# A change to a kernel

A Trainium2 kernel in Tile. Each change is traced through the code before it is run; then its result is given, and at the end why.

## The inputs

From the reference program:

~~~python
kernel_name = 'mk_decoder_postln_d4_seqx_r8_d4c26f'
~~~

The reference program's inputs, by name, type and shape:

~~~text
x: float32 [64, 64, 256]
ctx_2048: float32 [64, 64, 256]
mask_1xSxS2_ff0: float32 [1, 64, 64]
L0_attn_q_w: float32 [256, 256]
L0_attn_q_b: float32 [256]
L0_attn_k_w: float32 [16, 256]
L0_attn_k_b: float32 [16]
L0_attn_v_w: float32 [16, 256]
L0_attn_v_b: float32 [16]
L0_attn_o_w: float32 [256, 256]
L0_attn_o_b: float32 [256]
L0_ffn_wq_gate: int32 [704, 256]
L0_ffn_s_gate: float32 [704]
L0_ffn_wq_up: int32 [704, 256]
L0_ffn_s_up: float32 [704]
L0_ffn_wq_down: int32 [256, 704]
L0_ffn_s_down: float32 [256]
L1_attn_Wq: float32 [256, 2048]
L1_attn_bq: float32 [2048]
L1_attn_Wk: float32 [256, 128]
L1_attn_bk: float32 [128]
L1_attn_Wv: float32 [256, 128]
L1_attn_bv: float32 [128]
L1_attn_Wo: float32 [2048, 256]
L1_attn_bo: float32 [256]
L1_xattn_gamma: float32 []
L1_ffn_W_g: float32 [1024, 256]
L1_ffn_W_u: float32 [1024, 256]
L1_ffn_W_d: float32 [256, 1024]
L2_attn_w_qkv: float32 [768, 256]
L2_attn_w_swiglu: float32 [2048, 256]
L2_attn_w_out: float32 [256, 1024]
L2_xattn_w: float32 [256]
L2_xattn_u: float32 [256]
L2_ffn_weight: bfloat16 [256, 256]
L2_ffn_bias: bfloat16 [256]
L3_attn_Wq: float32 [256, 2048]
L3_attn_Wk: float32 [256, 2048]
L3_attn_Wv: float32 [256, 2048]
L3_attn_Wproj: float32 [2048, 256]
L3_attn_q_rms_w: float32 [128]
L3_attn_k_rms_w: float32 [128]
L3_attn_subln_w: float32 [128]
L3_xattn_Wq: float32 [256, 2048]
L3_xattn_bq: float32 [2048]
L3_xattn_Wk: float32 [256, 512]
L3_xattn_bk: float32 [512]
L3_xattn_Wv: float32 [256, 512]
L3_xattn_bv: float32 [512]
L3_xattn_Wo: float32 [2048, 256]
L3_xattn_qn_w: float32 [128]
L3_xattn_kn_w: float32 [128]
L3_ffn_w_fc: float32 [1024, 256]
L3_ffn_w_proj: float32 [256, 1024]
~~~

## The kernel

This version passes the check below. Parts that the changes do not touch are left out, as marked.

~~~python
import math
from contextlib import ExitStack
from types import SimpleNamespace
import concourse.bass as bass
import concourse.tile as tile
from concourse import bass_isa, mybir
from concourse.masks import make_identity
from concourse._compat import with_exitstack
F32 = mybir.dt.float32
BF16 = mybir.dt.bfloat16
FP8 = mybir.dt.float8e4
I32 = mybir.dt.int32
# ... lines 13 to 16 left out
P = 128
# ... lines 18 to 20 left out
NTOK = TG * P
# ... lines 22 to 26 left out
class Linear:
    def __init__(self, dec, shared):
# ... lines 29 to 33 left out
        dec.load(self.bias, dec.ins["l2_fb"].broadcast_to([P, D]))
# ... lines 35 to 38 left out
        nc.vector.tensor_scalar(self.wq, w, rws, None, ALU.mult, saturate=False)
        self.cols = dec.small(dec.n_groups, "xmax", bufs=1)
    def all_max(self, col, tag):
# ... lines 42 to 45 left out
        nc.vector.reciprocal(r, m)
        return m, r
    def largest(self, g):
        self.nc.vector.tensor_reduce(
            self.cols[:, g : g + 1], self.dec.X[g], AX.XY, ALU.max, apply_absolute_value=True
        )
# ... lines 52 to 58 left out
    def parts(self, g, pool, bank):
# ... lines 60 to 63 left out
        def quantized():
            st["xq"] = pool.tile([P, 2, NTOK], FP8, tag="xq8", name="xq8", bufs=1)
            for c in range(2):
                nc.vector.tensor_scalar(st["xq"][:, c, :], st["ps"][c], self.rxs, None, ALU.mult, saturate=False)
        def tiles(t0):
# ... lines 69 to 77 left out
            nc.vector.tensor_tensor(y, y, self.bias.unsqueeze(1).broadcast_to([P, 2, D]), ALU.add)
            nc.vector.tensor_tensor(x[:, t0 : t0 + 2, :], y, x[:, t0 : t0 + 2, :], ALU.add)
        ends = dec.normalized_parts(x, x)
        return [turn, quantized, lambda: tiles(0), lambda: tiles(2), *ends]
    def first(self, pool, bank, fill):
# ... lines 83 to 85 left out
        fill(5)
        self.scales()
        xq = pool.tile([P, 2, NTOK], FP8, tag="xq8", name="xq8", bufs=1)
# ... lines 89 to 114 left out
        fill(2)
        for t in range(TG):
            rows(t)
class ContextRows:
    def __init__(self, dec):
        self.dec = dec
        tiles = [(g, t) for g in range(dec.n_groups) for t in range(TG)][3::2][:14]
        self.dram = {}
        for g, t in tiles:
            for i in range(2):
                self.dram[g, t, i] = dec.tc.dram_tile([P, 512], F32, name=f"l3x_kv{i}_{g}_{t}")
        self.units = list(self.dram)
        self.tiles = set(tiles)
    def load(self):
        self.w = self.dec.keys_values_weight("l3x_wkv0")
    def fill(self, n, pool, tag, bufs, banks, copy):
        dec = self.dec
        while n and self.units:
            n -= 1
            g, t, i = self.units.pop(0)
            ps = dec.bank("kv", bufs=banks)
            for c in range(2):
                dec.nc.tensor.matmul(
                    ps, dec.CT[g][:, c, t * P : (t + 1) * P], self.w[:, i, c, :], start=c == 0, stop=c == 1
                )
            out = pool.tile([P, 512], F32, tag=tag, name="kv", bufs=bufs)
            copy(out, ps)
            dec.nc.sync.dma_start(out=self.dram[g, t, i], in_=out)
class L1Ffn:
    EPS = 1e-8
    def __init__(self, dec, shared):
        self.dec, self.nc, self.shared, self.state = dec, dec.nc, shared, {}
        self.ident = shared.tile([P, P], BF16, tag="ident", name="ident")
        self.nc.vector.tensor_copy(self.ident, dec.ident)
    def load(self):
# ... lines 150 to 154 left out
        for w, out, name in zip(self.raw, self.out, names):
            n = dec.ins[name].shape[1]
            dec.load(w.rearrange("p (c n) -> p c n", n=n), dec.ins[name].rearrange("(c p) n -> p c n", p=P))
            self.signs.append(out.rearrange("p (c n) -> p c n", n=n))
# ... lines 159 to 170 left out
    def quantize(self, g, pool=None):
# ... lines 172 to 177 left out
        def statistics():
            st["mv"], st["rstd"] = dec.mean_rstd(x, TG, self.EPS)
# ... lines 180 to 184 left out
        def scales():
            nc.vector.tensor_reduce(am, work, AX.X, ALU.max, apply_absolute_value=True)
            nc.vector.reciprocal(s, am)
# ... lines 188 to 196 left out
        halves = lambda f: [lambda: f(0), lambda: f(2)]
        return [statistics, *halves(normalize), scales, *halves(rounded), clipped]
    def turn(self, g, banks, row_banks, pool=None):
# ... lines 200 to 206 left out
        xt = pool.tile([P, 2, NTOK], BF16, tag="xt", name="xt")
        nc.scalar.copy(xt, ps)
        ps = flat(row_banks)
        for t in range(TG):
            nc.tensor.matmul(
                ps[:, t * P : (t + 1) * P], am[:, t : t + 1].broadcast_to([P, P]), dec.ident, start=True, stop=True
            )
        rows = pool.tile([P, NTOK], F32, tag="rows", name="rows")
        nc.scalar.copy(rows, ps)
        self.state[g] = xt, rows, am
class Decoder:
    def __init__(self, ctx, tc, ins, out):
        self.ctx, self.tc, self.nc = ctx, tc, tc.nc
        self.ins, self.out = ins, out
        self.n_groups = ins["x"].shape[0] // NTOK
        self.turn = 0
    def pool(self, ctx, name, bufs=2, **kw):
# ... lines 224 to 232 left out
    def small(self, n, tag, bufs=6):
# ... lines 234 to 239 left out
    def transpose4(self, in_blocks, name):
        ps = self.bank(name, tag="tr", bufs=2)
        for j, blk in enumerate(in_blocks):
            self.nc.tensor.transpose(ps[:, j * P : (j + 1) * P], blk, self.ident)
        return ps
    def transposed(self, src, pool, tag, bufs=None):
        xt = pool.tile([P, 2, NTOK], F32, tag=tag, name=tag, bufs=bufs)
# ... lines 247 to 250 left out
    def mean_rstd(self, src, n_tiles, eps):
        nc = self.nc
        n = src.shape[-1]
        parts = (n + 511) // 512
        st = self.smallp.tile([P, n_tiles, 6 * parts], F32, tag="bnst", name="bnst", bufs=4)
        mv = self.smallp.tile([P, n_tiles, 2], F32, tag="bnmv", name="bnmv", bufs=4)
        for t in range(n_tiles):
            for i in range(parts):
# ... lines 259 to 271 left out
    def normalized(self, out, z):
        for part in self.normalized_parts(out, z):
            part()
    def normalized_parts(self, out, z):
        nc, st = self.nc, {}
        def statistics():
            mv, rstd = self.mean_rstd(z, TG, 1e-5)
            st["mv"], st["rstd"] = mv, rstd
        def apply():
            nb = self.small(TG, "nmr", bufs=4)
            rstd = st["rstd"]
            nc.vector.scalar_tensor_tensor(nb, st["mv"][:, :, 0], -1.0, rstd, ALU.mult, ALU.mult)
            for t in range(TG):
                nc.scalar.activation(
                    out[:, t, :], z[:, t, :], AF.Identity, bias=nb[:, t : t + 1], scale=rstd[:, t : t + 1]
                )
        return [statistics, apply]
    def softmax_rows(self, p, scores, n, scale, sums):
# ... lines 290 to 294 left out
        for i in range(n):
            nc.scalar.activation(
# ... lines 297 to 301 left out
                accum_out=sums[:, i : i + 1],
            )
    def pipeline(self, items, stages):
        state = {}
# ... lines 306 to 313 left out
        return self.ring.tile([P, WCOLS], dtype, tag="w", name=name)
# ... lines 315 to 324 left out
    def spread(self, pool, name, n, dtype=F32):
        t = pool.tile([P, n], dtype, tag=name, name=name)
        self.load(t, self.ins[name].broadcast_to([P, n]))
# ... lines 328 to 330 left out
    def run(self, layers):
# ... lines 332 to 335 left out
        self.ring = self.pool(ctx, "ring", 8)
        self.X, self.CT, self.cns, self.l3_rows = [], [], [], []
        for g in range(self.n_groups):
            self.X.append(self.xpool.tile([P, TG, D], F32, tag=f"x{g}", name=f"x{g}"))
            self.CT.append(self.xpool.tile([P, 2, NTOK], F32, tag=f"ct{g}", name=f"ct{g}"))
# ... lines 341 to 345 left out
        steps = [
# ... lines 347 to 349 left out
        for n in layers:
            with ExitStack() as lctx:
                self.psum = self.pool(lctx, f"psum{n}", 2, space=PSUM, reuse_waits="tile")
                steps[n](lctx)
        for g in range(self.n_groups):
            for t in range(TG):
                at = g * NTOK + t * P
                nc.sync.dma_start(out=self.out[at : at + P, :], in_=self.X[g][:, t, :])
    def load_rows(self, g):
        if g < self.n_groups:
            self.load(self.X[g], self.ins["x"][g * NTOK : (g + 1) * NTOK, :].rearrange("(t p) d -> p t d", p=P))
    def load_context(self, g):
        rows = slice(g * NTOK, (g + 1) * NTOK)
# ... lines 363 to 365 left out
        self.cns.append(self.cn[:, g % 2])
        self.load(self.cns[g], self.ins["ctx"][rows, :].rearrange("(t p) d -> p t d", p=P))
    def constants(self):
# ... lines 369 to 371 left out
        def keep(t, pattern, base, mult, fill):
            nc.gpsimd.affine_select(
                out=t, in_=t, pattern=pattern, compare_op=ALU.is_ge, fill=fill, base=base, channel_multiplier=mult
# ... lines 375 to 381 left out
        self.same = new(P, "same")
# ... lines 383 to 415 left out
    def group_end(self, state, g, x, z, parts=1):
# ... lines 417 to 419 left out
        def apply(ts):
            if ts[0] == 0:
                nc.vector.scalar_tensor_tensor(nb, mv[:, :, 0], -1.0, rstd, ALU.mult, ALU.mult)
            for i in ts:
                nc.scalar.activation(
                    x[:, i, :], z[:, i, :], AF.Identity, bias=nb[:, i : i + 1], scale=rstd[:, i : i + 1]
                )
        n = TG // parts
        return [lambda i=i: apply(range(i * n, i * n + n)) for i in range(parts)]
    def channel_attention(self, state, p_tile, vt_tile, z_tile, s_banks, o_bank):
# ... lines 430 to 454 left out
        def divided(g, t):
            p, sm = state[g, t]
            nc.vector.reciprocal(sm, sm)
            vt = vt_tile()
            src = self.CT[g][:, :, t * P : (t + 1) * P].rearrange("p e (b s) -> p b e s", b=2)
            sums = sm.rearrange("p (b e) -> p b e", b=2)
            for b in range(2):
                nc.gpsimd.tensor_tensor(
                    vt[:, b], src[:, b], sums[:, b].unsqueeze(2).broadcast_to([P, 2, S]), ALU.mult
# ... lines 464 to 474 left out
        return scores, divided, values
# ... lines 476 to 485 left out
    def l0_attn(self, ctx):
# ... lines 487 to 489 left out
        wk = ctx.enter_context(self.tc.tile_pool(name="l0a", bufs=2, reuse_waits="tile"))
# ... lines 491 to 494 left out
        nc.vector.tensor_copy(mask, self.causal64.unsqueeze(1).broadcast_to([P, 4, S]))
# ... lines 496 to 501 left out
        wide = lambda a: a.unsqueeze(2).broadcast_to([P, 16, S])
        groups, state = {}, {}
        def prepare(g):
            xt = wk.tile([P, 2, NTOK], F32, tag="xt", name="xt", bufs=1)
            qT = wk.tile([P, 2, NTOK], F32, tag="qT", name="qT")
            kbd = wk.tile([P, 2, NTOK], F32, tag="kbd", name="kbd")
# ... lines 508 to 520 left out
            def keys_values():
# ... lines 522 to 536 left out
                nc.vector.tensor_tensor(v, psv, vb.unsqueeze(1).broadcast_to([P, TG, 16]), ALU.add)
# ... lines 538 to 540 left out
            def queries(h):
                if h == 0:
                    nc.gpsimd.tensor_tensor(xb, self.X[g], ob.unsqueeze(1).broadcast_to([P, TG, D]), ALU.add)
# ... lines 544 to 553 left out
        def scores(g, t):
# ... lines 555 to 572 left out
            nc.vector.tensor_tensor(s, s4, mx4.unsqueeze(3).broadcast_to([P, 4, 4, S]), ALU.subtract)
# ... lines 574 to 576 left out
        def probabilities(s):
# ... lines 578 to 580 left out
            nc.vector.reciprocal(sm, sm)
            nc.gpsimd.tensor_tensor(s3, s3, wide(sm), ALU.mult)
        def turned(s):
            pts = []
            for h in range(2):
# ... lines 586 to 590 left out
                pts.append(pt)
# ... lines 592 to 610 left out
        def ended(g, t, ps):
            xb, z = groups[g][3:]
            self.tile_sum(groups, g, t, z, ps[:, :D], xb[:, t, :])
            if t == TG - 1:
                ends.extend(self.group_end(groups, g, self.X[g], z, 2))
        ends = []
        tiles = [(g, t) for g in range(self.n_groups) for t in range(TG)]
# ... lines 618 to 629 left out
        E = mybir.EngineType
        with self.tc.manual_schedule(engines={E.PE, E.Activation, E.DVE, E.Pool, E.SP}):
            for part in prepare(0):
                part()
            parts = []
            for i in range(n + TG + 2):
                behind = ends.pop(0) if ends else None
                if 4 <= i <= n + 3:
                    ended(*tiles[i - 4], state.pop((i - 4, "ps")))
                if i < n:
                    g, t = tiles[i]
                    if t == 0 and g + 1 < self.n_groups:
                        parts = prepare(g + 1)
# ... lines 643 to 651 left out
                if parts:
                    parts.pop(0)()
# ... lines 654 to 658 left out
                if behind:
                    behind()
# ... lines 661 to 666 left out
            for part in ends:
                part()
    def l0_both(self, ctx):
# ... lines 670 to 672 left out
        wk = ctx.enter_context(self.tc.tile_pool(name="l0b", bufs=2, reuse_waits="tile"))
        ws = []
        for name, sc_name, n, parts in (
# ... lines 676 to 678 left out
        ):
# ... lines 680 to 682 left out
            r3 = raw[:, : parts * n].rearrange("p (c n) -> p c n", c=parts)
            w3 = raw.bitcast(F32)[:, : parts * n].rearrange("p (c n) -> p c n", c=parts)
            self.load(r3[:, :full, :], ins[name][: full * P, :].rearrange("(c p) n -> p c n", p=P))
            blocks = [(slice(0, P), c) for c in range(full)]
            if full < parts:
                rest = slice(0, ins[name].shape[0] - full * P)
                self.load(r3[rest, full, :], ins[name][full * P :, :])
                blocks.append((rest, full))
# ... lines 691 to 694 left out
            ws.append(w3)
        wg, wu, wd = ws
        state, ends = {}, []
        scores, divided, values = self.channel_attention(
# ... lines 699 to 705 left out
        def turn(g):
            xt = wk.tile([P, 2, NTOK], F32, tag="xt", name="xt")
# ... lines 708 to 713 left out
        def hidden(g, i):
# ... lines 715 to 720 left out
            h = wk.tile([P, NTOK], F32, tag="hid", name="hid", bufs=4)
# ... lines 722 to 724 left out
        def down(g, i):
            h, n = state.pop((g, "h", i))
            if i == 0:
                state[g, "acc"] = [
                    self.psum.tile([P, 2, D], F32, tag="acc", name="acc", bufs=2) for _ in range(2)
# ... lines 730 to 742 left out
        units = [(g, i) for g in range(self.n_groups) for i in range(HC)]
        at = {HC * (g - 1) + t - (1 if g == 1 else 2): (g, t) for g in range(1, self.n_groups) for t in range(TG)}
        self.l1_weights()
        E = mybir.EngineType
        with self.tc.manual_schedule(engines={E.PE, E.Activation, E.DVE, E.Pool}):
            turn(0)
            for u in range(-1, len(units) + 2):
                behind = ends.pop(0) if ends else None
                if 0 <= u < len(units):
                    hidden(*units[u])
                if behind:
                    behind()
                if u - 1 in at:
                    divided(*at[u - 1])
                if u in at:
                    scores(*at[u])
                if u >= 0 and (u + 1) % HC == 0 and (u + 1) // HC < self.n_groups:
# ... lines 760 to 768 left out
            for part in ends:
                part()
    def l1_weights(self):
# ... lines 772 to 778 left out
        for i in range(2):
            r = self.weight(f"l1_wo{i}").rearrange("p (h n) -> p h n", h=8)
            self.load(r, ins["l1_wo"][i * 8 * DH : (i + 1) * 8 * DH, :].rearrange("(h p) n -> p h n", p=P))
            raw.append(r.rearrange("p h n -> p n h"))
# ... lines 783 to 785 left out
    def l1_output_weight(self, first):
        nc = self.nc
        wo, half, raw = self.l1w[2:]
        if first:
            nc.vector.tensor_reduce(wo, raw[0], AX.X, ALU.add)
            nc.vector.tensor_copy(self.l1_ident, self.ident)
            nc.vector.tensor_copy(
                self.l1_mask.rearrange("p (t n) -> p t n", t=TG), self.same.unsqueeze(1).broadcast_to([P, TG, P])
# ... lines 794 to 797 left out
    def l1_turn(self, g, bank):
        nc, xt = self.nc, self.l1_xt[:, g % 2]
        for c, copy in enumerate((nc.vector.tensor_copy, nc.scalar.copy)):
# ... lines 801 to 804 left out
    def l1_attn(self, ctx):
        nc = self.nc
        DH = 128
        wk = ctx.enter_context(self.tc.tile_pool(name="l1a", bufs=2, reuse_waits="tile"))
# ... lines 809 to 812 left out
        state, ends = {}, []
        def ring(name):
            return self.bank(name, tag="tr", bufs=3)
        def keys_values(g):
            xt = self.l1_xt[:, g % 2]
            for name, w_, b_ in (("kT", wkk, bk), ("vT", wvv, bv)):
                t_ = wk.tile([P, NTOK], F32, tag=name, name=name)
# ... lines 820 to 841 left out
        def turned(g):
# ... lines 843 to 848 left out
            nc.vector.reciprocal(sm, sm)
            xb = wk.tile([P, TG, D], F32, tag="xb", name="xb", bufs=3)
            nc.gpsimd.tensor_tensor(xb, self.X[g], bo.unsqueeze(1).broadcast_to([P, TG, D]), ALU.add)
            state[g, "pt"] = pt, xb
        def values(g):
            pt, xb = state.pop((g, "pt"))
            _, sm, v = state.pop(g)
# ... lines 856 to 858 left out
            ot = wk.tile([P, NTOK], F32, tag="ot", name="ot")
            nc.scalar.copy(ot, ps)
            state[g, "o"] = ot, sm, xb
        def output(g):
            ot, sm, xb = state.pop((g, "o"))
            pss = []
            for t in range(TG):
                if t % 2 == 0:
                    pss.append(self.psum.tile([P, 2, D], F32, tag="acc", name="o", bufs=2))
                nc.tensor.matmul(pss[-1][:, t % 2, :], ot[:, t * P : (t + 1) * P], wo, start=True, stop=True)
            state[g, "z"] = wk.tile([P, TG, D], F32, tag="z", name="z"), pss, sm, xb
        def sums(g, half):
# ... lines 871 to 884 left out
        n = self.n_groups
        E = mybir.EngineType
        with self.tc.manual_schedule(engines={E.PE, E.Activation, E.DVE, E.Pool}):
            for i in range(n + 4):
                behind = ends.pop(0) if ends else None
                if i + 1 < n:
                    self.l1_turn(i + 1, lambda: ring("xt"))
                if behind:
                    behind()
# ... lines 894 to 897 left out
                if i >= 4:
                    sums(i - 4, 1)
                if i < n:
                    keys_values(i)
                if 3 <= i <= n + 2:
                    output(i - 3)
                    sums(i - 3, 0)
                if 2 <= i <= n + 1:
                    values(i - 2)
            for part in ends:
                part()
    def l1_both(self, ctx):
        shared = self.pool(ctx, "l1b", 1)
        later, first = [], L1Ffn(self, shared)
        for body in (self.l1_xattn, self.l1_ffn):
            with ExitStack() as part:
                self.psum = self.pool(part, "psum_" + body.__name__, 2, space=PSUM, reuse_waits="tile")
                body(part, shared, later, first)
    def l1_xattn(self, ctx, shared, later, first):
        nc, ins = self.nc, self.ins
        wk = self.pool(ctx, "l1x", 2)
# ... lines 919 to 935 left out
        dram = lambda name, shape: [
            self.tc.dram_tile(shape, F32, name=f"l1x_{name}{g}") for g in range(self.n_groups)
        ]
        xd, rd, sd, qd = (dram(n, [NTOK, D]) for n in "xrsq")
# ... lines 940 to 942 left out
        state = {}
        def load(g, t):
# ... lines 945 to 947 left out
            for r in range(4):
                rows = slice(t * P + 32 * r, t * P + 32 * r + 32)
                part = slice(32 * r, 32 * r + 8)
                self.load(
                    cr[i][part],
                    ins["ctx"][g * NTOK + rows.start : g * NTOK + rows.stop, :].rearrange("(j d) c -> d j c", d=8),
                )
                self.load(xr[i][part], xd[g][rows, :].rearrange("(j d) c -> d j c", d=8))
            self.load(xr[i][8:P:32].rearrange("r j q -> r (j q)"), none)
        def scored(new, old, j, half):
            sqs, sks = [], []
            for k in range(2):
                if new is not None:
                    sqs.append(bank("sq"))
            for k in range(2):
                if old is not None:
                    sks.append(bank("sk"))
            group = lambda r: slice(32 * r, 32 * r + 32)
            ra, rb = 2 * half, 2 - 2 * half
            for n in range(2):
                part = slice(n * P, (n + 1) * P)
                for k, ps in enumerate(sqs):
                    x_, c_, rows = xr[new % NB], cr[new % NB], group(ra + k)
                    nc.tensor.matmul(ps[:, n, :], x_[rows, j, part], c_[rows, j, :], start=True, stop=True)
                for k, ps in enumerate(sks):
                    x_, c_, rows = xr[old % NB], cr[old % NB], group(rb + k)
                    nc.tensor.matmul(ps[:, n, :], c_[rows, j, part], x_[rows, j, :], start=True, stop=True)
            for k, ps in enumerate(sqs):
# ... lines 976 to 979 left out
            for k, ps in enumerate(sks):
# ... lines 981 to 1011 left out
        def store(i):
# ... lines 1013 to 1022 left out
            if t == TG - 1:
                sm = shared.tile([NH, D], F32, tag="sm", name="sm", bufs=2)
                self.load(sm, sd[g][:NH, :])
                later[:] = [
                    (4, lambda: inverted(g, sm)), (2, lambda: fetched(g)), (3, lambda: added(g)),
                    (2, lambda: normalized(g)),
# ... lines 1029 to 1031 left out
        def inverted(g, sm):
            nc.vector.reciprocal(sm, sm)
            nc.vector.tensor_scalar(sm, sm, gamma[:NH, 0:1], None, ALU.mult)
            nc.sync.dma_start(
                out=qd[g].rearrange("(h d) c -> h d c", d=8), in_=sm.unsqueeze(1).broadcast_to([NH, 8, D])
# ... lines 1037 to 1045 left out
        def normalized(g):
            z = state.pop((g, "z"))
            mv, rstd = self.mean_rstd(z, TG, 1e-5)
            for t in range(TG):
                nc.gpsimd.tensor_scalar(
                    self.X[g][:, t, :], z[:, t, :], mv[:, t, 0:1], rstd[:, t : t + 1], ALU.subtract, ALU.mult
                )
        tiles = [(g, t) for g in range(self.n_groups) for t in range(TG)]
# ... lines 1054 to 1056 left out
        engines = {mybir.EngineType.PE, mybir.EngineType.Activation, mybir.EngineType.DVE}
        before, turn, wait, units = None, None, 0, 0
        first.load()
        ahead = first.weights() + first.quantize(0) + [lambda: first.turn(0, bank("xt"), bank("rows"))]
        with self.tc.manual_schedule(engines=engines):
            for step in range(n + 2):
# ... lines 1063 to 1066 left out
                for j in range(4):
# ... lines 1068 to 1078 left out
                    if before is not None:
                        weighted(*before)
                    before = (old, j, es) if old is not None else None
# ... lines 1082 to 1084 left out
            weighted(*before)
    def quantized_rows(self, out, src, n_tiles, n, eps, work, levels):
# ... lines 1087 to 1094 left out
        nc.vector.reciprocal(s, am)
# ... lines 1096 to 1106 left out
    def l1_ffn(self, ctx, shared, later, first):
        nc = self.nc
        HC = 8
        wk = ctx.enter_context(self.tc.tile_pool(name="l1f", bufs=2, reuse_waits="tile"))
        wg, wu, wd = first.signs
        state = first.state
        def hidden(g, i):
            xt, rows, _ = state[g]
# ... lines 1115 to 1118 left out
            h = wk.tile([P, NTOK], F32, tag="hid", name="hid", bufs=5)
# ... lines 1120 to 1123 left out
        def down(g, i):
            h = state.pop((g, i))
            if i == 0:
                state[g, "acc"] = [
                    self.psum.tile([P, 2, D], F32, tag="acc", name="acc", bufs=2) for _ in range(2)
# ... lines 1129 to 1143 left out
        with self.tc.manual_schedule(engines={mybir.EngineType.PE}):
            units = [(g, i) for g in range(self.n_groups) for i in range(HC)]
            parts, wait = [], 0
            for n in range(len(units) + 2):
                if n < len(units):
                    g, i = units[n]
                    if i == 0 and g + 1 < self.n_groups:
                        parts = first.quantize(g + 1, wk)
# ... lines 1152 to 1154 left out
                if n < len(units):
                    for _ in range(2 if i < 3 else 1):
                        if parts:
                            parts.pop(0)()
                    if i == HC - 2 and g + 1 < self.n_groups:
# ... lines 1160 to 1164 left out
    def l2_l3(self, ctx):
        shared = self.pool(ctx, "l2s", 1)
        linear = Linear(self, shared)
        self.context = ContextRows(self)
        for body in (self.l2_mix, self.l3_attentions):
            with ExitStack() as part:
                self.psum = self.pool(part, "psum_" + body.__name__, 2, space=PSUM, reuse_waits="tile")
                body(part, linear)
    def l2_mix(self, ctx, linear):
        nc, ins = self.nc, self.ins
        EPS, HC, NB = 1.1920929e-07, 8, NTOK // S
        wk = self.pool(ctx, "l2m", 2)
# ... lines 1177 to 1179 left out
        for c in range(2):
            w = self.weight(f"l2_wsg{c}")
            self.load(w, ins["l2_wsg"][c * P : (c + 1) * P, :])
            wsg.append(w)
# ... lines 1184 to 1189 left out
        fill = lambda n: context.fill(n, wk, "hid", 4, 3, nc.scalar.copy)
        w, u = self.column("l2_w", 2), self.column("l2_u", 2)
        decay = wk.tile([P, 2, NB, S], F32, tag="decay", name="decay", bufs=1)
        for c in range(2):
            nc.vector.tensor_copy(decay[:, c], w[:, c : c + 1].unsqueeze(2).broadcast_to([P, NB, S]))
            nc.vector.memset(decay[:, c, :, 0:1], NEG_INF)
        state = {}
# ... lines 1197 to 1206 left out
        def start(g):
# ... lines 1208 to 1215 left out
            xt = wk.tile([P, 2, NTOK], F32, tag="xt", name="xt")
            for c in range(2):
                turned(x, xt[:, c, :], c)
            y = wk.tile([P, TG, D], F32, tag="y", name="y", bufs=1)
            state[g] = [xt, em, r, y]
        def qkv(g, t):
            xt, em, r, _ = state[g]
            pqk, pv = bank("qk"), bank("v")
            for ps, c0, n in ((pqk, 0, 512), (pv, 512, D)):
                for c in range(2):
                    nc.tensor.matmul(
                        ps[:, :n], xt[:, c, t * P : (t + 1) * P], wqkv[:, c, c0 : c0 + n], start=c == 0, stop=c == 1
                    )
            s2 = self.small(2, "ss2")
            for i in range(2):
                sq = wk.tile([P, D], F32, tag="sq", name="sq")
                nc.scalar.activation(sq, pqk[:, i * D : (i + 1) * D], AF.Square, accum_out=s2[:, i : i + 1])
            nc.vector.scalar_tensor_tensor(
                s2, s2, 1.0 / D, em[:, t : t + 1].broadcast_to([P, 2]), ALU.mult, ALU.add
            )
            nc.gpsimd.tensor_tensor(s2, s2, self.neg_half[:, :2], ALU.pow)
            eq = wk.tile([P, D], F32, tag="eq", name="eq", bufs=3)
            nc.scalar.activation(eq, pqk[:, :D], AF.Exp, scale=s2[:, 0:1])
            wv = wk.tile([P, 2, D], F32, tag="wv", name="wv")
            nc.scalar.activation(wv[:, 1, :], pqk[:, D:], AF.Exp, scale=s2[:, 1:2])
            nc.vector.scalar_tensor_tensor(wv[:, 0, :], pv[:, :D], r[:, t : t + 1], wv[:, 1, :], ALU.mult, ALU.mult)
            nc.gpsimd.tensor_scalar(eq, eq, 1.0, None, ALU.add)
            state[g, t] = eq, wv
        def mixed(g, t):
            eq, wv = state.pop((g, t))
            ps = bank("cum")
            nc.tensor.matmul(ps, self.tri, wv.rearrange("p i d -> p (i d)"), start=True, stop=True)
            nc.vector.scalar_tensor_tensor(eq, ps[:, D:], 1e-6, eq, ALU.add, ALU.mult)
            nc.vector.reciprocal(eq, eq)
            nc.vector.tensor_tensor(state[g][3][:, t, :], ps[:, :D], eq, ALU.mult)
        def outputs_turned(g):
            y = state.pop(g)[3]
            yt = wk.tile([P, 2, NTOK], F32, tag="yt", name="yt")
            for c in range(2):
                turned(y, yt[:, c, :], c)
            state[g, "yt"] = yt
        def hidden(g, i):
            yt = state[g, "yt"]
            pg, pu = self.bank("gate", bufs=3), self.bank("up", bufs=3)
            for ps, c0 in ((pg, 1024), (pu, 0)):
                for c in range(2):
                    nc.tensor.matmul(
                        ps, wsg[c][:, c0 + i * P : c0 + (i + 1) * P], yt[:, c, :], start=c == 0, stop=c == 1
                    )
            h = wk.tile([P, NTOK], F32, tag="hid", name="hid", bufs=4)
            nc.scalar.activation(h, pg, AF.Silu)
            nc.vector.tensor_tensor(h, h, pu, ALU.mult)
            state[g, "h", i] = h
        def down(g, i):
            h = state.pop((g, "h", i))
            if i == 0:
                state[g, "acc"] = [
                    self.psum.tile([P, 2, D], F32, tag="acc", name="acc", bufs=2) for _ in range(2)
                ]
            for t in range(TG):
                nc.tensor.matmul(
                    state[g, "acc"][t // 2][:, t % 2, :], h[:, t * P : (t + 1) * P], wout[:, i, :],
                    start=i == 0 and t % 2 == 0, stop=i == HC - 1, skip_group_check=True,
                )
            if i < HC - 1:
                return
            x, acc = self.X[g], state.pop((g, "acc"))
            z = wk.tile([P, TG, D], F32, tag="z", name="z")
            for t in range(TG):
                nc.vector.scalar_tensor_tensor(
                    z[:, t, :], x[:, t, :], 2.0, acc[t // 2][:, t % 2, :], ALU.mult, ALU.add
                )
            self.normalized(x, z)
        def recurrence(g):
            x, v = self.X[g], self.CT[g]
            last = g == self.n_groups - 1
            ks = {}
            if not last:
                k = wk.tile([P, 2, NTOK], F32, tag="k", name="k", bufs=1)
            y = wk.tile([P, 2, NTOK], F32, tag="yx", name="yx", bufs=1)
            halves = []
# ... lines 1297 to 1304 stand in the diff
                    nc.gpsimd.memset(o[:, 0:1], NEG_INF)
                    nc.vector.tensor_tensor_scan(
                        o[:, 1:], decay[:, c].rearrange("p b t -> p (b t)"), ks[c], 0.0, ALU.add, ALU.max
                    )
                def factors(c=c, o=o, e=e):
                    nc.vector.scalar_tensor_tensor(
                        e[:, 0, :], o[:, :NTOK], u[:, c : c + 1], ks[c], ALU.subtract, ALU.subtract
                    )
                    nc.vector.scalar_tensor_tensor(
                        e[:, 1, :], o[:, :NTOK], w[:, c : c + 1], ks[c], ALU.add, ALU.subtract
                    )
                    nc.vector.memset(e[:, 0:2, :].rearrange("p i (b t) -> p i b t", b=NB)[:, :, :, 0:1], NEG_INF)
                    nc.scalar.activation(e[:, 2:4, :], e[:, 0:2, :], AF.Relu)
                    if last:
                        nc.scalar.activation(e[:, 2:4, :], e[:, 2:4, :], AF.Exp, scale=-1.0)
                    nc.scalar.activation(e[:, 0:2, :], e[:, 0:2, :], AF.Relu, scale=-1.0)
                    rest = e[:, 0:2, :] if last else e
                    nc.scalar.activation(rest, rest, AF.Exp, scale=-1.0)
                def sums(c=c, e=e, ev=ev, pq=pq):
                    eng = nc.gpsimd if last and c == 1 else nc.vector
                    eng.tensor_tensor(
                        ev, e[:, 2:4, :], v[:, c, :].unsqueeze(1).broadcast_to([P, 2, NTOK]), ALU.mult
# ... lines 1327 to 1344 stand in the diff
                    ps = bank("yx")
                    for j in range(2):
                        for c in range(2):
                            at = (2 * i + j) * P
                            nc.tensor.transpose(
                                ps[:, j * D + c * P : j * D + (c + 1) * P], y[:, c, at : at + P], self.ident
                            )
# ... lines 1352 to 1365 stand in the diff
                mixed(g, t - 1)
            return [
# ... lines 1368 to 1376 stand in the diff
                if n < len(slots):
                    g, i = slots[n]
                    if i == 0:
                        parts = mixing(g + 1) if g + 1 < self.n_groups else []
                    hidden(g, i)
# ... lines 1382 to 1406 stand in the diff
        sq = wk.tile([P, 4, P], F32, tag="sq", name="sq")
        nc.scalar.activation(sq, p3, AF.Square)
        r = self.small(4, "hr" + tag)
        nc.vector.tensor_reduce(r, sq, AX.X, ALU.add)
        self.rsqrt(r, r, 1.0 / P, eps)
        nc.vector.tensor_tensor(out, p3, r.unsqueeze(2).broadcast_to([P, 4, P]), ALU.mult)
    def heads_transposed(self, wk, src, tag, scale=None, bufs=2):
        ps = self.transpose4([src[:, h, :] for h in range(4)], tag)
        out = wk.tile([P, 4, P], F32, tag=tag, name=tag, bufs=bufs)
        flat = out.rearrange("p h t -> p (h t)")
        if scale is None:
            self.copy(flat, ps)
        else:
            nc = self.nc
            nc.scalar.activation(flat, ps, AF.Copy, scale=scale)
        return out
    def project(self, ps, lhs, w, cols, bias=None):
        for c in range(2):
            self.nc.tensor.matmul(ps, lhs(c), w(c, cols), start=c == 0, stop=c == 1 and bias is None)
        if bias is not None:
            self.add_row(ps, bias)
    def head_probs(self, wk, qT, kT, bias, kv_shared):
        nc = self.nc
        ps = self.bank("s")
        for h in range(4):
            k = kT if kv_shared else kT[:, h, :]
            nc.tensor.matmul(ps[:, h * P : (h + 1) * P], qT[:, h, :], k, start=True, stop=True)
        s = wk.tile([P, 4, P], F32, tag="s", name="s")
        nc.vector.scalar_tensor_tensor(
            s, ps.rearrange("p (h i) -> p h i", h=4), 1.0 / math.sqrt(P), bias, ALU.mult, ALU.add
        )
        sm = self.small(4, "smh")
        self.softmax_rows(s, s, 4, 1.0, sm)
        nc.vector.reciprocal(sm, sm)
        return s, sm
    def head_values(self, wk, s, sm, v, kv_shared):
        nc = self.nc
        pt = self.heads_transposed(wk, s, "pt")
        ps = self.bank("pv")
        for h in range(4):
            vv = v if kv_shared else v[:, h, :]
            nc.tensor.matmul(ps[:, h * P : (h + 1) * P], pt[:, h, :], vv, start=True, stop=True)
        y = wk.tile([P, 4, P], F32, tag="y", name="y")
        nc.vector.tensor_tensor(
            y, ps.rearrange("p (h d) -> p h d", h=4), sm.unsqueeze(2).broadcast_to([P, 4, P]), ALU.mult
        )
        return y
    def head_output(self, acc, yt, w, hb):
        for h in range(4):
            n = 4 * hb + h
            self.nc.tensor.matmul(
                acc[:, :D], yt[:, h, :], w[n // 8][:, (n % 8) * D : (n % 8 + 1) * D], start=n == 0, stop=n == 15
            )
    def head_units(self):
        return [(g, t, hb) for g in range(self.n_groups) for t in range(TG) for hb in range(4)]
    def big_weight(self, name):
        ws = []
        for i in range(2):
            w = self.weight(f"{name}{i}")
            if self.ins[name].shape[0] == D:
                self.load(w, self.ins[name][i * P : (i + 1) * P, :])
            else:
                self.load(
                    w.rearrange("p (h n) -> p h n", n=D),
                    self.ins[name][i * 1024 : (i + 1) * 1024, :].rearrange("(h p) n -> p h n", p=P),
                )
            ws.append(w)
        return ws
    def keys_values_weight(self, name):
        w = self.weight(name).rearrange("p (i c n) -> p i c n", i=2, c=2)
        for i, n in enumerate(("l3x_wk", "l3x_wv")):
            self.load(w[:, i], self.ins[n].rearrange("(c p) n -> p c n", p=P))
        return w
    def distances(self, pool):
        nc = self.nc
        half = lambda b: slice(b * S, (b + 1) * S)
        dist = pool.tile([P, S], F32, tag="dist", name="dist", bufs=1)
        for b in range(2):
            nc.gpsimd.iota(
                dist[half(b)], pattern=[[1, S]], base=0, channel_multiplier=-1, allow_small_or_imprecise_dtypes=True
# ... lines 1487 to 1495 left out
    def l3_attentions(self, ctx, linear):
        wk = ctx.enter_context(self.tc.tile_pool(name="l3a", bufs=2, reuse_waits="tile"))
        steps = [(g, t, hb) for g in range(self.n_groups) for t in range(TG) for hb in range(2)]
        n = len(steps)
        none = lambda *a: None
        with self.tc.manual_schedule(engines={mybir.EngineType.PE}):
            one, two = self.l3_attn(wk, steps, linear), self.l3_xattn(wk, steps)
# ... lines 1503 to 1556 left out
    def l3_attn(self, wk, steps, linear):
        nc = self.nc
        EPS = 1e-5
        fill = lambda n: self.context.fill(n, wk, "q", 3, 2, nc.scalar.copy)
# ... lines 1561 to 1564 left out
        wide = lambda a, n: a.unsqueeze(2).broadcast_to([P, a.shape[1], n])
        xts, zs, state, accs = {}, {}, {}, {}
        def projected(i, w, u, tag, bufs):
            g, t, hb = steps[i]
# ... lines 1569 to 1605 left out
        def scores(i):
            hb = steps[i][2]
# ... lines 1608 to 1631 left out
        def values(i):
            pt, sm = state.pop((i, "pt")), state.pop((i, "s"))[1]
            pss = [self.bank("y", tag="y", bufs=2) for _ in range(2)]
# ... lines 1635 to 1645 left out
            for h2 in range(2):
# ... lines 1647 to 1650 left out
                ys.append(y)
# ... lines 1652 to 1661 left out
        def output(i):
            g, t, hb = steps[i]
# ... lines 1664 to 1678 left out
        def start(i):
            g, t, hb = steps[i]
            if (t, hb) == (0, 0):
                if g + 1 < self.n_groups:
                    ahead[:] = linear.parts(g + 1, wk, bank)
# ... lines 1684 to 1687 left out
        def end(i):
            g, t, hb = steps[i]
# ... lines 1690 to 1695 left out
            if (t, hb) == (TG - 1, 0) and g + 1 < self.n_groups:
                xts[g + 1] = self.transposed(self.X[g + 1], wk, "xt")
        ahead, bank = [], lambda name: self.bank(name, bufs=2)
        linear.first(wk, bank, fill)
        (wq, wkk), wv, wp = self.l3a_qk, self.big_weight("l3a_wv"), self.big_weight("l3a_wproj")
        bias = self.distances(wk)
        xts[0] = wk.tile([P, 2, NTOK], F32, tag="xt", name="xt")
# ... lines 1703 to 1706 left out
    def l3_xattn(self, wk, steps):
# ... lines 1708 to 1716 left out
        def load():
# ... lines 1718 to 1720 left out
            self.load(w.bq, ins["l3x_bq"].broadcast_to([P, WCOLS]))
        def load_biases():
            both_ = wk.tile([P, 2, 512], F32, tag="bias", name="biases", bufs=1)
            w.bk, w.bv = both_[:, 0], both_[:, 1]
            for t, name in ((w.bk, "l3x_bk"), (w.bv, "l3x_bv")):
                self.load(t, ins[name].broadcast_to([P, 512]))
# ... lines 1727 to 1729 left out
        xts, zs, tiles, state, context = {}, {}, {}, {}, self.context
# ... lines 1731 to 1735 left out
        def ready(i):
            return steps[i][:2] in context.tiles
        def loaded(i):
            for k, name in enumerate("kv"):
                t = wk.tile([P, 4, P], F32, tag=name, name=name, bufs=2)
                self.load(t.rearrange("p h d -> p (h d)"), context.dram[(*steps[i][:2], k)])
# ... lines 1742 to 1753 left out
        def query(i, u):
            g, t, hb = steps[i]
            if u == 0:
                state[i, "r"] = self.small(8, "hrq")
                if hb == 0:
# ... lines 1759 to 1764 left out
                    nc.gpsimd.tensor_tensor(k, k, r.unsqueeze(2).broadcast_to([P, 4, P]), ALU.mult)
# ... lines 1766 to 1772 left out
        def late(i):
            g, t, hb = steps[i]
# ... lines 1775 to 1785 left out
        def key_turned(i):
            g, t, hb = steps[i]
            if hb == 0:
                tiles[g, t, "k"] = self.heads_transposed(wk, state.pop((i, "k")), "kT", both, bufs=3)
        def scores(i):
            g, t, hb = steps[i]
# ... lines 1792 to 1799 left out
            wide = lambda a: a.unsqueeze(2).broadcast_to([P, 8, S])
            s = wk.tile([P, 8, S], F32, tag="s", name="s")
            nc.vector.tensor_tensor(s, ps.rearrange("p (h k) -> p h k", h=8), wide(r), ALU.mult)
            nc.vector.tensor_tensor(s, s, mask.unsqueeze(1).broadcast_to([P, 8, S]), ALU.add)
# ... lines 1804 to 1808 left out
            nc.vector.reciprocal(sm, sm)
# ... lines 1810 to 1817 left out
        def values(i):
            g, t, hb = steps[i]
            pt, (v, vs) = state.pop((i, "pt")), tiles[g, t, "v"]
            pss = [self.bank("y", tag="y", bufs=2) for _ in range(2)]
# ... lines 1822 to 1830 left out
            for h2 in range(2):
                yt = wk.tile([P, 4, P], F32, tag=("y", "yt")[h2], name="yt", bufs=2)
                self.copy(yt.rearrange("p j q -> p (j q)"), pss[h2])
                yts.append(yt)
            state[i, "yt"] = yts
        def output(i):
            g, t, hb = steps[i]
# ... lines 1838 to 1856 left out
        def end(i):
            g, t, hb = steps[i]
            if (t, hb) == (TG - 1, 0) and g + 1 < self.n_groups:
                rows(g + 1)
            if hb == 1 and i + 1 < len(steps) and ready(i + 1):
                loaded(i + 1)
            if len(steps) - i in (12, 8):
# ... lines 1864 to 1872 left out
    def ternary(self, name):
# ... lines 1874 to 1878 left out
        nc.vector.tensor_reduce(col, w, AX.X, ALU.add, apply_absolute_value=True)
# ... lines 1880 to 1884 left out
        for i in range(4):
            part = w[:, i * 512 : (i + 1) * 512]
            below = self.CT[3 + i // 2][:, i % 2, :]
            nc.gpsimd.tensor_scalar(below, part, thr[:, 1:2], None, ALU.is_lt)
            nc.vector.scalar_tensor_tensor(part, part, thr[:, 0:1], below, ALU.is_gt, ALU.subtract)
        return w.rearrange("p (c n) -> p c n", n=n), gam
    def l3_quantized(self, out, src, n):
        nc, st = self.nc, {}
        def statistics():
            mv, rstd = self.mean_rstd(src, n, 1e-6)
            nb = self.small(n, "nmr", bufs=4)
            nc.vector.scalar_tensor_tensor(nb, mv[:, :, 0], -1.0, rstd, ALU.mult, ALU.mult)
            st["nb"], st["rstd"] = nb, rstd
        def normalized(ts):
            for t in ts:
                nc.scalar.activation(
                    out[:, t, :], src[:, t, :], AF.Identity, bias=st["nb"][:, t : t + 1], scale=st["rstd"][:, t : t + 1]
                )
        def clipped():
# ... lines 1904 to 1906 left out
            nc.vector.reciprocal(s, am)
# ... lines 1908 to 1912 left out
        return [statistics, lambda: normalized(range(half)), lambda: normalized(range(half, n)), clipped]
    def l3_prepare(self, g):
        rows = self.CT[g].rearrange("p c n -> p (c n)").rearrange("p (t d) -> p t d", t=TG)
        self.l3_rows.append(rows)
        return self.l3_quantized(rows, self.X[g], TG)
    def l3_ffn(self, ctx):
# ... lines 1919 to 1923 left out
        wk = self.pool(ctx, "l3f", 2)
        groups, state = {}, {}
        def turn(g):
            xt = wk.tile([P, 2, NTOK], F32, tag="xt", name="xt")
# ... lines 1928 to 1931 left out
        def hidden(g, t):
# ... lines 1933 to 1943 left out
            for part in self.l3_quantized(hn, h, 1):
                part()
# ... lines 1946 to 1961 left out
        tiles = [(g, t) for g in range(self.n_groups) for t in range(TG)]
        n = len(tiles)
        with self.tc.manual_schedule(engines={mybir.EngineType.PE}):
            for g in range(len(self.l3_rows), AHEAD):
                for part in self.l3_prepare(g):
                    part()
            turn(0)
            parts = []
            for i in range(n + 2):
                if i >= 2:
                    ht = turned(state.pop(i - 2))
                if i < n:
                    g, t = tiles[i]
                    if t == 0 and g + AHEAD < self.n_groups:
                        parts += self.l3_prepare(g + AHEAD)
                    if t == TG - 1 and g + 1 < self.n_groups:
# ... lines 1978 to 1981 left out
                if parts:
                    parts.pop(0)()
# ... lines 1984 to 2065 left out
~~~

## The check

Each version is built for the chip and then run in the instruction-level simulator with its race detector on. The run must end, and the outputs must be finite and agree with the reference within bounds. A version can fail by a data race, a semaphore race, a deadlock, NaN or inf, wrong values, a read of memory that it has not written, or a refusal by the build. The simulator fills memory that was never written with NaN and refuses most reads of bytes that still belong to an earlier tile. Tile gives a tile its slot at its first write; tiles of one tag take their slots in the order in which the code first writes them, while other ready work may be reordered; a deadlock over slots is found when the kernel is built.

## Change 1, to the kernel above

~~~diff
--- before.py
+++ after.py
@@ -1297,8 +1297,9 @@
             for c in range(2):
                 e = es[c]
                 o = wk.tile([P, NTOK + 1], F32, tag="o", name="o", bufs=1)
-                pq = wk.tile([P, 2, NTOK + 1], F32, tag="pq", name="pq", bufs=1)
-                ev = wk.tile([P, 2, NTOK], F32, tag="ev", name="ev", bufs=1)
+                own = last and c == 1
+                pq = wk.tile([P, 2, NTOK], F32, tag="xt" if own else "pq", name="pq", bufs=2 if own else 1)
+                ev = wk.tile([P, 2, NTOK], F32, tag="k" if own else "ev", name="ev", bufs=1)
                 def keys(c=c):
                     ks[c] = turned(x, None if last else k[:, c, :], c)
                 def maximum(c=c, o=o):
@@ -1327,18 +1328,20 @@
                     )
                     nc.gpsimd.memset(pq[:, :, 0:1], 0.0)
                     for i, add in enumerate((ev[:, 1, :], e[:, 3, :])):
-                        nc.vector.tensor_tensor_scan(pq[:, i, 1:], e[:, 1, :], add, 0.0, ALU.mult, ALU.add)
+                        nc.vector.tensor_tensor_scan(
+                            pq[:, i, 1:], e[:, 1, : NTOK - 1], add[:, : NTOK - 1], 0.0, ALU.mult, ALU.add
+                        )
                 def outputs(c=c, e=e, ev=ev, pq=pq):
                     eng = nc.gpsimd if last and c == 0 else nc.vector
                     eng.tensor_tensor(
-                        pq[:, :, :NTOK], pq[:, :, :NTOK], e[:, 0, :].unsqueeze(1).broadcast_to([P, 2, NTOK]), ALU.mult
+                        pq, pq, e[:, 0, :].unsqueeze(1).broadcast_to([P, 2, NTOK]), ALU.mult
                     )
-                    eng.tensor_tensor(pq[:, 1, :NTOK], pq[:, 1, :NTOK], e[:, 2, :], ALU.add)
-                    eng.tensor_tensor(pq[:, 0, :NTOK], pq[:, 0, :NTOK], ev[:, 0, :], ALU.add)
+                    eng.tensor_tensor(pq[:, 1, :], pq[:, 1, :], e[:, 2, :], ALU.add)
+                    eng.tensor_tensor(pq[:, 0, :], pq[:, 0, :], ev[:, 0, :], ALU.add)
                 def divided(c=c, pq=pq):
-                    nc.vector.reciprocal(pq[:, 1, :NTOK], pq[:, 1, :NTOK])
-                    nc.vector.tensor_tensor(y[:, c, :], pq[:, 0, :NTOK], pq[:, 1, :NTOK], ALU.mult)
-                halves.append(([keys], [maximum, factors], [sums, outputs], [divided]))
+                    nc.vector.reciprocal(pq[:, 1, :], pq[:, 1, :])
+                    nc.vector.tensor_tensor(y[:, c, :], pq[:, 0, :], pq[:, 1, :], ALU.mult)
+                halves.append(([keys], [maximum, factors], [sums, outputs, divided]))
             def finish():
                 z = wk.tile([P, TG, D], F32, tag="z", name="z")
                 for i in range(2):
@@ -1352,14 +1355,9 @@
                     nc.vector.tensor_tensor(
                         z[:, 2 * i : 2 * i + 2, :], ps.rearrange("p (t d) -> p t d", t=2), x[:, 2 * i : 2 * i + 2, :], ALU.add
                     )
-                self.normalized(x, z)
-                linear.largest(g)
-            if not last:
-                halves = [(a, b, c + d) for a, b, c, d in halves]
+                return [*self.normalized_parts(x, z), lambda: linear.largest(g)]
             steps = [part for parts in zip(*halves) for half in parts for part in half]
-            if last:
-                steps[-2:] = steps[:-3:-1]
-            return steps + [lambda: None, finish]
+            return steps, finish
         def mixing(g):
             def two(t):
                 qkv(g, t)
@@ -1368,9 +1366,11 @@
                 lambda: start(g), lambda: qkv(g, 0), lambda: two(1), lambda: two(2), lambda: two(3),
                 lambda: mixed(g, 3), lambda: None, lambda: outputs_turned(g),
             ]
+        def ended(parts):
+            for part in parts:
+                part()
         with self.tc.manual_schedule(engines={mybir.EngineType.PE}):
-            for part in mixing(0):
-                part()
+            ended(mixing(0))
             slots = [(g, i) for g in range(self.n_groups) for i in range(HC)]
             parts, behind, done = [], [], []
             for n in range(len(slots) + 2):
@@ -1382,25 +1382,43 @@
                 if n >= 2:
                     down(*slots[n - 2])
                     if slots[n - 2][1] == HC - 1:
-                        behind += [(n + 2, part) for part in recurrence(slots[n - 2][0])]
-                        if slots[n - 2][0] == self.n_groups - 2:
-                            finish, behind[-1] = behind[-1][1], (0, lambda: None)
+                        g = slots[n - 2][0]
+                        if g < self.n_groups - 1:
+                            steps, before = recurrence(g)
+                            if g < self.n_groups - 2:
+                                steps += [lambda: None, lambda f=before: ended(f())]
+                            behind += [(n + 2, part) for part in steps]
                 if n == len(slots) - 1:
-                    h = state[g, "h", i]
+                    h = state[slots[n][0], "h", slots[n][1]]
                     nc.scalar.activation(self.small(1, "none", bufs=1), h[:, 0:1], AF.Exp, scale=0.0)
                 for _ in range(2 if n < len(slots) - HC else 3):
                     if behind and n >= behind[0][0]:
                         behind.pop(0)[1]()
                 if parts:
                     parts.pop(0)()
-            fill(6)
+            ended(part for _, part in behind)
+        with self.tc.manual_schedule(engines={mybir.EngineType.PE, mybir.EngineType.DVE}):
+            fill(3)
+            statistics, apply, largest = before()
+            statistics()
+            fill(1)
             self.l3a_qk = [self.big_weight(name) for name in ("l3a_wq", "l3a_wk")]
-            for k, (_, part) in enumerate(behind):
-                if k == len(behind) - 1:
-                    fill(15)
-                part()
-                if k == 5:
-                    finish()
+            (keys0, keys1, *factors, sums0, outputs0, divided0, sums1, outputs1, divided1), finish = recurrence(
+                self.n_groups - 1
+            )
+            keys0()
+            keys1()
+            ended(factors)
+            fill(17)
+            sums0()
+            outputs0()
+            apply()
+            sums1()
+            outputs1()
+            largest()
+            divided1()
+            divided0()
+            ended(finish())
     def head_rms(self, wk, ps, out, eps, tag):
         nc = self.nc
         p3 = ps.rearrange("p (h d) -> p h d", h=4)
~~~

### Trace

1. Hunks in order.
 - Buffers: `pq` narrows from [P,2,513] to [P,2,512]. For the last group's c=1, `pq` takes tag "xt" (bufs 2) and `ev` takes tag "k" (bufs 1).
 - Scans: 511 steps instead of 512. `outputs` and `divided` work on the whole `pq`, and `divided` joins the third list.
 - `finish` returns three parts, and `recurrence` returns `steps, finish`.
 - New `ended(parts)`. The loop handles groups below the last, keeping `finish` in `before`.
 - Tail: a new block with PE and DVE in manual order, fills 3+1+17, and the last group's parts by name.

2. Shapes of the scans. Old: `pq[:, i, 1:]` had 512 columns. New: 513-1 becomes 512-1 = 511, against `e[:, 1, : NTOK - 1]` = 511 and `add[:, : NTOK - 1]` = 511. Column t+1 is e[t]*pq[t]+add[t] for t = 0..510, the same recurrence; the dropped column 512 was never read, since every old reader stopped at `:NTOK`. Is any of the 512 columns read unwritten? Column 0 comes from `nc.gpsimd.memset(pq[:, :, 0:1], 0.0)`, and 1..511 from the scans, for i=0 and 1. `outputs` multiplies [P,2,512] by a broadcast [P,2,512]. All bytes have a writer.

3. Borrowed tags. "xt" tiles in `start` are `wk.tile([P, 2, NTOK], F32, tag="xt", name="xt")` in a pool of 2, so 4096 bytes per partition and two slots, matching `bufs=2`. First writes come as xt of groups ..., last-1, last, then pq1. pq1 takes a slot whose xt was read only by `qkv` matmuls of an earlier group, issued long before. "k" is [P,2,NTOK] with bufs=1: its last tile belongs to group last-1, read as `ks[c]` in `maximum` and `factors`. The last group has `if not last`, so it makes no k and ev1 is the only further tile. No size grows, while "pq" shrinks by 8 bytes.

4. Could ev0/ev1 or pq0/pq1 collide now that `divided0()` runs after `divided1()`? pq0 is in "pq", pq1 in "xt", ev0 in "ev" and ev1 in "k": four distinct tags, so pq0 may live until the end. For earlier groups both halves share "pq" with bufs 1, and the list order is sums0, outputs0, divided0, sums1, so pq0's last reader precedes pq1's first write.

5. Step unpacking. `halves` holds ([keys],[maximum,factors],[sums,outputs,divided]) twice. zip gives k0,k1,m0,f0,m1,f1,s0,o0,d0,s1,o1,d1: 12 items. The tail takes two keys, six named at the end and four in `*factors`. The order m0,f0,m1,f1 matters for "o" with bufs 1: o1's memset follows the readers of o0 in f0. This holds.

6. Loop trips. HC=8. Fourteen context tiles from `[3::2][:14]` imply about 8 groups, so 64 slots and n = 0..65. Group g finishes `down` at n = 8g+9. g=0: n=9, 14 steps due from n=11, two a trip, done at 17, the trip of the next group's end. g=5: n=49, steps from 51: ten by 55, three at 56, one at 57. g=6: n=57, twelve steps due from 59 at three a trip, done at 62. g=7: n=65, no recurrence in the loop. Then `ended(part for _, part in behind)` is empty, and `before` is g=6's `finish`. Each group below 6 gets its `finish` through `lambda f=before: ended(f())`, bound by default argument, and its `largest` within.

7. The reassigned `g`. `g = slots[n - 2][0]` comes after `hidden(g, i)` and `mixing(g + 1)`, and the next trip resets it while n < 64. The Exp preload now reads `state[slots[n][0], "h", slots[n][1]]`; at n=63 that is (7,"h",7), created this trip and popped only at n=65. So the rebinding harms nothing.

8. Does every group get its maximum and its normalization? `before()` returns statistics, apply, largest for g=6, exactly three for the unpacking. `largest()` comes after `apply()`; its read of `self.dec.X[g]` depends on the activations' writes. Group 7 goes through `ended(finish())`. Fills: 3+1+17 = 21, as 6+15 before; with 5 and 2 in `first` that makes 28 units, all DRAM tiles.

9. Single-buffered y, tag "yx". Group 6's y is read by the transposes in `before()`, group 7's y is first written in `divided1()`, later in both PE and DVE order. The writer waits on transposes already queued. Tag "z": down(7)'s z, z6, z7 with two slots; the third needs down(7)'s z free, whose readers are the normalization issued at n=65 and do not depend on z7.

10. Manual DVE order as a deadlock candidate. DVE sequence: z6 adds, statistics, m0,f0,m1,f1, s0, apply's small product, s1, outputs1, largest, divided1, divided0, finish. Cross waits: the z6 adds need transposes behind fill(3), whose banks are drained by `nc.scalar.copy`. m0 needs keys0's transposes. s0 needs ACT's Exp. s1 needs the Pool product ev1, which needs e1 from ACT. `largest` needs ACT's apply, which needs nb, earlier on DVE. divided0 needs Pool's outputs0, which needs s0. Each wait points to an instruction earlier in code. Could fill(17) block keys? The key banks are released by f0 and f1, which do not wait on those fills, so PE stalls at most for a while. The bodies of `bank` and `turned` are left out.

11. es reuse: f0 of group 7 overwrites `es[0]` after group 6's sums and outputs, ended by n=62. Its cross-engine readers are tracked by Tile. In the last case ACT writes `e[:, 2:4, :]` Exp before the `e[:, 0:2, :]` Exp, unchanged.

12. Operand legality. Pool operands in outputs0 and ev1 are pq, e, ev and `v` from CT, all SBUF; the Trainium skill's PSUM page bars Pool from PSUM, and `ks` in PSUM is read only by DVE operations with one such tensor. The scans keep SBUF inputs.

13. Ring weights: `big_weight` moves behind `statistics()`, four "w" slots whose former holders were read by `qkv`/`hidden`/`down` matmuls, all issued already. `self.l3a_qk` is still set before `l3_attn`.

14. Weighing: no certain fault appears. The riskiest access is pq1 in the "xt" slot, closed by equal shape, `bufs=2` and the earlier `qkv` reads. The residual risk is the new DVE manual order, where every traced wait points backwards. The forecast is a pass.

Verdict before the run: it passes the check (chance of passing: 83 in 100).

### Result

The version passed the check. It also gave the right result on a Trainium2 chip.

## Why change 1 passed

A near version deadlocked:

~~~text
DeadlockException: Deadlock detected!
Tile pq_16964 (needed by I-17124, InstMemset from kernel.py::1328) is waiting for a slot of tag 'pq' (without tag= or offset=, a tile's tag is its name) of pool 'l2m' (bufs=1); all of that tag's slots are held by pq_16961.
Tile l3a_wproj0_17315 (needed by I-17316, InstDMACopy from kernel.py::316) is waiting for a slot of tag 'w' of pool 'ring' (bufs=8); all of that tag's slots are held by l2x_e1_14183, l3a_wk0_16955, l3a_wk1_16957, l3a_wq0_16951, l3a_wq1_16953, l3a_wv0_17311, l3a_wv1_17313, l3x_wkv0_14184.
If the tiles on a line above must be live at the same time, raise bufs= for their tag or give some of them another tag.
[cut]
~~~

From that version to this one (the hunks that bear on the fault; one other is left out):

~~~diff
--- before.py
+++ after.py
@@ -1298,6 +1298,7 @@
                 e = es[c]
                 o = wk.tile([P, NTOK + 1], F32, tag="o", name="o", bufs=1)
-                pq = wk.tile([P, 2, NTOK + 1], F32, tag="pq", name="pq", bufs=1)
-                ev = wk.tile([P, 2, NTOK], F32, tag="ev", name="ev", bufs=1)
+                own = last and c == 1
+                pq = wk.tile([P, 2, NTOK], F32, tag="xt" if own else "pq", name="pq", bufs=2 if own else 1)
+                ev = wk.tile([P, 2, NTOK], F32, tag="k" if own else "ev", name="ev", bufs=1)
                 def keys(c=c):
                     ks[c] = turned(x, None if last else k[:, c, :], c)
@@ -1328,15 +1329,17 @@
                     nc.gpsimd.memset(pq[:, :, 0:1], 0.0)
                     for i, add in enumerate((ev[:, 1, :], e[:, 3, :])):
-                        nc.vector.tensor_tensor_scan(pq[:, i, 1:], e[:, 1, :], add, 0.0, ALU.mult, ALU.add)
+                        nc.vector.tensor_tensor_scan(
+                            pq[:, i, 1:], e[:, 1, : NTOK - 1], add[:, : NTOK - 1], 0.0, ALU.mult, ALU.add
+                        )
                 def outputs(c=c, e=e, ev=ev, pq=pq):
                     eng = nc.gpsimd if last and c == 0 else nc.vector
                     eng.tensor_tensor(
-                        pq[:, :, :NTOK], pq[:, :, :NTOK], e[:, 0, :].unsqueeze(1).broadcast_to([P, 2, NTOK]), ALU.mult
+                        pq, pq, e[:, 0, :].unsqueeze(1).broadcast_to([P, 2, NTOK]), ALU.mult
                     )
-                    eng.tensor_tensor(pq[:, 1, :NTOK], pq[:, 1, :NTOK], e[:, 2, :], ALU.add)
-                    eng.tensor_tensor(pq[:, 0, :NTOK], pq[:, 0, :NTOK], ev[:, 0, :], ALU.add)
+                    eng.tensor_tensor(pq[:, 1, :], pq[:, 1, :], e[:, 2, :], ALU.add)
+                    eng.tensor_tensor(pq[:, 0, :], pq[:, 0, :], ev[:, 0, :], ALU.add)
                 def divided(c=c, pq=pq):
-                    nc.vector.reciprocal(pq[:, 1, :NTOK], pq[:, 1, :NTOK])
-                    nc.vector.tensor_tensor(y[:, c, :], pq[:, 0, :NTOK], pq[:, 1, :NTOK], ALU.mult)
+                    nc.vector.reciprocal(pq[:, 1, :], pq[:, 1, :])
+                    nc.vector.tensor_tensor(y[:, c, :], pq[:, 0, :], pq[:, 1, :], ALU.mult)
                 halves.append(([keys], [maximum, factors], [sums, outputs, divided]))
             def finish():
@@ -1404,10 +1410,8 @@
             keys1()
             ended(factors)
-            statistics, apply, largest = before()
-            fill(15)
-            statistics()
+            fill(17)
             sums0()
+            outputs0()
             apply()
-            outputs0()
             sums1()
             outputs1()
~~~

The easiest place to break is the tail's DVE order: `sums1()` and `outputs1()` come before `divided1()` and `divided0()`. The first half's `pq` is therefore still unread by its `divided` when the second half's `pq` is first written, by `nc.gpsimd.memset(pq[:, :, 0:1], 0.0)`. Both must be live at once.

The line that allows this is `tag="xt" if own else "pq"`, with `bufs=2 if own else 1`. Narrowing `pq` to 2 × 512 F32, 4096 bytes, makes it exactly the size of an "xt" tile.

The near version kept both halves in tag "pq" with `bufs=1`. Its message says `pq_16964`, needed by the InstMemset I-17124, waits while `pq_16961` holds the only slot. The message names no releaser. By the code it is `divided0()`, held behind `sums1()` in the manual DVE order, and the second half's scans write the second `pq` too, so they need that same slot. The cycle closes.

The second line, `l3a_wproj0_17315` waiting on the ring, is likely a consequence: `l2x_e1_14183` still holds a slot because the second half cannot finish. The slot rule comes from the message and the stated Tile behaviour; the order comes from the code. Earlier groups may share "pq", since their list runs sums, outputs, divided for one half before the next. Moving `outputs0()` before `apply()` does not release the slot.

The trace in hindsight. Step 4 decided it: it found the first half's `pq` outliving the second half's first write and closed that with distinct tags, which the near version's deadlock confirms as the real risk. Step 14 ranks the borrowed "xt" slot as riskiest and quotes equal shape; the live overlap of step 4 was the sharper point, though step 14 keeps the DVE order as residual.

The recount agrees: 12 steps, 511 scan columns, 3+1+17 = 21 fills, 28 units, 14 steps done at trip 17.

Step 10 rested partly on the left-out `bank` and `turned`, step 12 on `turned` for where `ks` lies, and step 13 on left-out ring allocations for its former holders. The pass settles that the build finds no slot cycle; the reported chip run gave the right result.

To carry over. When steps of two halves are reordered under a manual engine order that lists the engine of the first tile's last reader, check for each tag with `bufs=1` whether that reader still comes before the instructions on that engine that need the second tile; if it does not, give the two tiles separate slots or move the reader back before those instructions.
